# A change to a kernel

A Trainium2 kernel in raw Bass. Each change is traced through the code before it is run; then its result is given, and at the end why.

## The inputs

From the reference program:

~~~python
kernel_name = 'mk_macaron_d1_jaxref_r8_0c277a'
_drawn_inputs = setup_inputs
def setup_inputs(seed: int=0):
    np.random.seed(seed)
    _w = jnp.asarray
    def _L0_attn_setup():
        import jax, jax.numpy as jnp
        import numpy as np
        DIM_HEAD = 128
        HEADS = 16
        SCALE = DIM_HEAD ** (-0.5)
        def rotate_half(t):
            x1, x2 = jnp.split(t, 2, axis=-1)
            return jnp.concatenate((-x2, x1), axis=-1)
        def apply_rope(pos, t):
            return t * jnp.cos(pos) + rotate_half(t) * jnp.sin(pos)
        key = jax.random.key(seed)
        k0, k1, k2, k3 = jax.random.split(key, 4)
        b, n, dim = (2, 256, 256)
        inner = HEADS * DIM_HEAD
        return {'x': jax.random.normal(k0, (b, n, dim), jnp.float32), 'Wq': jax.random.normal(k1, (dim, inner), jnp.float32) * 0.02, 'Wkv': jax.random.normal(k2, (dim, 2 * DIM_HEAD), jnp.float32) * 0.02, 'Wout': jax.random.normal(k3, (inner, dim), jnp.float32) * 0.02}
    _L0_attn_in = _L0_attn_setup()
    def _L0_ffn_setup():
        import jax, jax.numpy as jnp
        import numpy as np
        B, S, H = (2, 256, 256)
        E, K, F = (32, 4, 176)
        FS = 704
        EPS = 1e-06
        CAP = 128
        key = jax.random.key(seed)
        ks = jax.random.split(key, 10)
        s = 0.02
        return {'hidden_states': jax.random.normal(ks[0], (B, S, H), jnp.float32), 'w_norm': 1.0 + 0.02 * jax.random.normal(ks[1], (H,), jnp.float32), 'w_router': s * jax.random.normal(ks[2], (H, E), jnp.float32), 'w_gate': s * jax.random.normal(ks[3], (E, H, F), jnp.float32), 'w_up': s * jax.random.normal(ks[4], (E, H, F), jnp.float32), 'w_down': s * jax.random.normal(ks[5], (E, F, H), jnp.float32), 'sw_gate': s * jax.random.normal(ks[6], (H, FS), jnp.float32), 'sw_up': s * jax.random.normal(ks[7], (H, FS), jnp.float32), 'sw_down': s * jax.random.normal(ks[8], (FS, H), jnp.float32), 'w_shared_gate': s * jax.random.normal(ks[9], (H, 1), jnp.float32)}
    _L0_ffn_in = _L0_ffn_setup()
    _d = {'L0_attn_x': _L0_attn_in['x'], 'L0_attn_Wq': _L0_attn_in['Wq'], 'L0_attn_Wkv': _L0_attn_in['Wkv'], 'L0_attn_Wout': _L0_attn_in['Wout'], 'L0_ffn_w_norm': _L0_ffn_in['w_norm'], 'L0_ffn_w_router': _L0_ffn_in['w_router'], 'L0_ffn_w_gate': _L0_ffn_in['w_gate'], 'L0_ffn_w_up': _L0_ffn_in['w_up'], 'L0_ffn_w_down': _L0_ffn_in['w_down'], 'L0_ffn_sw_gate': _L0_ffn_in['sw_gate'], 'L0_ffn_sw_up': _L0_ffn_in['sw_up'], 'L0_ffn_sw_down': _L0_ffn_in['sw_down'], 'L0_ffn_w_shared_gate': _L0_ffn_in['w_shared_gate']}
    _x0 = _d['L0_attn_x']
    _d['L0_attn_x'] = jax.random.normal(jax.random.fold_in(jax.random.key(seed), 1), (2, 1024, 256), dtype=_x0.dtype)
    del _x0
    return _d
def setup_inputs(seed=0):
    import zlib
    import numpy as np
    out = dict(_drawn_inputs(seed))
    spreads = {}
    factors = {'L0_attn_Wq': 8.0,
     'L0_attn_Wkv': 3.587,
     'L0_attn_Wout': 3.387,
     'L0_ffn_w_norm': 8.0,
     'L0_ffn_w_router': 8.0,
     'L0_ffn_w_gate': 8.0,
     'L0_ffn_w_up': 8.0,
     'L0_ffn_w_down': 8.0,
     'L0_ffn_sw_gate': 6.951,
     'L0_ffn_sw_up': 6.852,
     'L0_ffn_sw_down': 6.84,
     'L0_ffn_w_shared_gate': 8.0}
    for name, (base, spread) in spreads.items():
        noise = np.random.default_rng([zlib.crc32(name.encode()), seed]).standard_normal(out[name].shape)
        drawn = base * np.exp(spread * noise) if base else spread * noise
        out[name] = jnp.asarray(drawn.astype(out[name].dtype))
    for name, factor in factors.items():
        out[name] = (out[name] * factor).astype(out[name].dtype)
    return out
~~~

## The kernel

This version passes the check below. Parts that the changes do not touch are left out, as marked.

~~~python
from contextlib import ExitStack
import numpy as np
import concourse.bass as bass
from concourse import mybir
F32 = mybir.dt.float32
F32R = mybir.dt.float32r
F16 = mybir.dt.float16
BF16 = mybir.dt.bfloat16
U32 = mybir.dt.uint32
ALU = mybir.AluOpType
ACT = mybir.ActivationFunctionType
AX = mybir.AxisListType.X
P = 128
BATCH, SEQ, D = 2, 1024, 256
NT = BATCH * SEQ // P
DC = D // P
BLK = 4
NB = NT // BLK
# ... lines 19 to 24 stand in the diff
FT = -(-FS // P)
HEADS, DH = 16, 128
HG = 4
# ... lines 28 to 33 stand in the diff
W_LOADS = 4
MASKED = -3e38
EXP_ZERO = -87.3
FAR = 65536.0
MAGIC = 12582912.0
EG, AS, BS = 16, 8, 16
CONST = {}
# ... lines 41 to 47 left out
def constants():
    c = np.zeros((P, CONST_COLS), np.float32)
    def put(name, value):
        at, n = CONST[name]
# ... lines 52 to 66 left out
def one(i):
    return bass.ds(i, 1)
class Chain:
    def __init__(self, eng, sem):
        self.eng, self.sem, self.base, self.n = eng, sem, 0, 0
    def link(self, ins):
        self.n += 1
        ins.then_inc(self.sem, 1)
        self.eng.wait_ge(self.sem, self.base + self.n)
# ... lines 76 to 82 left out
    (w_hi, w_lo), (x_hi, x_lo) = w, x
    nc.tensor.matmul(out, w_hi, x_hi, start=start, stop=False)
    nc.tensor.matmul(out, w_hi, x_lo, start=False, stop=False)
    return nc.tensor.matmul(out, w_lo, x_hi, start=False, stop=stop)
def ffn(nc, layer, env):
    ctx = ExitStack()
    def sb(name, shape, dt):
        return ctx.enter_context(nc.sbuf_tensor(f"{name}_{layer}", shape, dt))
    semaphores = []
    def sem(name):
        semaphores.append(nc.alloc_semaphore(name=f"{name}_{layer}"))
        return semaphores[-1]
    with ctx:
        x, const, bank = env["x"], env["const"], env["bank"]
        ident, ones_b, before_b = env["ident"], env["ones_b"], env["before_b"]
        w_norm, w_route = env["w_norm"], env["w_route"]
        xr_dram, y_dram = env["xr_dram"], env["y_dram"]
# ... lines 100 to 108 stand in the diff
        rstd = sb("rstd", [P, NT], F32)
        shift = sb("shift", [P, NT], F32)
        msq = sb("msq", [P, NT], F32)
        rrms = sb("rrms", [P, NT], F32)
        logitsT = [sb(f"logitsT{k}", [E + 1, BLK * P], F32) for k in range(2)]
# ... lines 114 to 117 left out
        probs = sb("probs", [P, NT, E], F32)
# ... lines 119 to 126 left out
        wk = sb("wk", [P, NT, TOPK], F32)
# ... lines 128 to 144 left out
        ws_gate = [sb(f"ws_gate{k}", [P, DC, FT * P], F32R) for k in range(2)]
        ws_up = [sb(f"ws_up{k}", [P, DC, FT * P], F32R) for k in range(2)]
        ws_down = [sb(f"ws_down{k}", [P, FT, D], F32R) for k in range(2)]
        s_gate = [sb(f"s_gate{k}", [P, SBT], F32) for k in range(2)]
        s_upc = [sb(f"s_upc{k}", [P, SBT], F32) for k in range(2)]
# ... lines 150 to 157 stand in the diff
        e_hid = [table_own[:, :, :, :].rearrange("p g e b -> p (g e b)")[:, k * FE:(k + 1) * FE] for k in range(2)]
        e_hidT = [s_sum[k][0:FH, :].rearrange("p (c t) -> p c t", c=2) for k in range(2)]
        ye = [hot_a[:, 4 * k:4 * k + 4, :, :].rearrange("p t e a -> p (t e a)").bitcast(F32) for k in range(4)]
        back = [xr[0][:, :, :], xr[1][:, :, :], xTf[:, :, :].rearrange("p c (a d) -> p (c a) d", d=D),
                onehot[:, :, :, :].rearrange("p t k e -> p (t k e)").bitcast(F32).rearrange("p (k d) -> p k d", k=TOPK)]
# ... lines 163 to 165 left out
        LAST = FS - (FT - 1) * P
        def col(name):
            at, n = CONST[name]
            return const[:, at:at + n]
        names = ("moments mv_ready ve_ready rstd_ready msq_ready rrms_ready pool_own h_ready xr_ready xr_turned xTf_ready "
# ... lines 171 to 177 stand in the diff
        we_in = [sem(f"we_in{k}") for k in range(2)]
        xe_in = [sem(f"xe_in{k}") for k in range(4)]
        ye_out = [sem(f"ye_out{k}") for k in range(4)]
        back_in = [sem(f"back_in{k}") for k in range(4)]
        def load_pair(sp, pair, k):
# ... lines 183 to 185 left out
            for q in range(2):
                sp.dma_start(we_gu[k][:, q, :, 0, :], g[one(pair), :, q].rearrange("n p c f -> (n p) c f")).then_inc(we_in[k], 16)
                sp.dma_start(we_gu[k][:, q, :, 1, :], u[one(pair), :, q].rearrange("n p c f -> (n p) c f")).then_inc(we_in[k], 16)
                sp.dma_start(we_down[0:FH, k, q], d[one(pair), :, q].rearrange("n p c f -> (n p) c f")).then_inc(we_in[k], 16)
        block = ctx.enter_context(nc.Block())
        @block.sync
        def _(sp):
# ... lines 193 to 207 left out
            sp.wait_ge(s["tableT_ready"], 2)
            for a in range(AS):
                sp.dma_start(source[a * BS:(a + 1) * BS, :], tableT[:, a, :]).then_inc(s["source_ready"], 16)
            y_rows = y_dram.rearrange("(e c) d -> e c d", c=CAP)
            def store_y(e, k):
                sp.wait_ge(s["ye_ready"], e + 3)
                sp.dma_start(y_rows[one(e)].rearrange("e c d -> (e c) d"), ye[k]).then_inc(ye_out[k], 16)
            with sp.Fori(0, E // 4 - 1) as it:
                for q in range(4):
                    store_y(it * 4 + q, q)
                    if q % 2:
                        sp.wait_ge(s["y_done"], it * 4 + q + 1)
# ... lines 220 to 225 stand in the diff
                    sp.wait_ge(s["out_ready"], t + 1)
                    sp.dma_start(out_rows[one(t)].rearrange("n p d -> (n p) d"),
                                 x[:, one(t), :].rearrange("p n d -> p (n d)")).then_inc(s["out_done"], 16)
                sp.wait_ge(s["out_done"], 16 * NT)
            for k in range(4):
                sp.wait_ge(ye_out[k], 16 * E // 4 + 16)
        @block.gpsimd
        def _(pool):
            if layer == 0:
                make_tables(nc, pool, env)
            nc.gpsimd.memset(half_p[:, :], -0.5).then_inc(s["pool_own"], 1)
            for w in (ws_gate, ws_up):
                for k in range(2):
                    nc.gpsimd.memset(w[k][:, :, FS:].bitcast(F32), 0.0).then_inc(s["ws_zero"], 1)
# ... lines 240 to 247 left out
                    nc.gpsimd.tensor_tensor(rstd[:, b], ve[:, b], half_p[:, b], ALU.pow).then_inc(s["rstd_ready"], 1)
# ... lines 249 to 260 left out
                nc.gpsimd.tensor_tensor(w[1][p, c, f], raw[p, c, f], w[0][p, c, f].bitcast(F32), ALU.subtract).then_inc(s["ws_ready"], 1)
# ... lines 262 to 265 left out
                    nc.gpsimd.tensor_tensor(s_val[n % 2][:, :], s_gate[n % 2][:, :], s_upc[n % 2][:, :], ALU.mult).then_inc(s["s_val_ready"], 1)
# ... lines 267 to 273 left out
                    nc.gpsimd.tensor_tensor(h[:, t, :], h[:, t, :], s_sum[t % 2][:, :], ALU.add).then_inc(s["so_used"], 1)
# ... lines 275 to 301 left out
        def _(act):
# ... lines 303 to 361 left out
            with act.Fori(0, E // 4) as it:
# ... lines 363 to 366 left out
                for q in range(4):
# ... lines 368 to 370 left out
                    nc.scalar.activation(e_gate[q % 2][:, :], bank(2 + q % 2)[:, 0:FE], ACT.Silu).then_inc(s["e_act"], 1)
                    act.wait_ge(s["e_hid_turned"], it * 4 + q + 1)
                    nc.scalar.copy(e_hidT[q % 2][:, :, :], bank(6 + q % 2)[0:FH, 0:2 * P].rearrange("p (c t) -> p c t", c=2)).then_inc(s["e_hidT_ready"], 1)
# ... lines 374 to 376 left out
        def _(dve):
            own = Chain(dve, s["dve_own"])
            link = own.link
            dve.sem_inc(s["e_hid_ready"], 2)
            dve.sem_inc(s["ye_ready"], 2)
            def moments(blk):
# ... lines 383 to 391 stand in the diff
                nc.vector.tensor_scalar(ve[:, b], mv[:, b, 1], LN_EPS, None, ALU.add).then_inc(s["ve_ready"], 1)
            def mean_squares(blk):
                b = slice(blk * BLK, (blk + 1) * BLK)
                dve.wait_ge(s["rstd_ready"], blk + 1)
                link(nc.vector.tensor_tensor(msq[:, b], mv[:, b, 1], rstd[:, b], ALU.mult))
                nc.vector.scalar_tensor_tensor(shift[:, b], mv[:, b, 0], -1.0, rstd[:, b], ALU.mult, ALU.mult)
                link(nc.vector.tensor_tensor(msq[:, b], msq[:, b], rstd[:, b], ALU.mult))
                nc.vector.tensor_scalar(msq[:, b], msq[:, b], RMS_EPS, None, ALU.add).then_inc(s["msq_ready"], 1)
            def rows(blk):
                dve.wait_ge(s["rrms_ready"], blk + 1)
                if layer == 0 and blk == 0:
                    dve.wait_ge(env["w_in"], 16 * W_LOADS)
                if blk >= 2:
                    dve.wait_ge(s["xr_turned"], DC * (blk - 1))
                    dve.wait_ge(xr_saved[blk % 2], 16 * (blk // 2))
                for q in range(BLK):
                    t = blk * BLK + q
                    dve.wait_ge(s["h_ready"], t + 1)
                    nc.vector.scalar_tensor_tensor(xr[blk % 2][:, q, :], h[:, t, :], rrms[:, t:t + 1], w_norm[:, :],
                                                   ALU.mult, ALU.mult).then_inc(s["xr_ready"], 1)
            def turned(blk):
# ... lines 413 to 500 left out
            with dve.Fori(0, E // 4) as it:
                def rows_out(q):
# ... lines 503 to 505 left out
                    nc.vector.tensor_copy(ye[q], bank(4 + q % 2)[:, 0:D]).then_inc(s["ye_ready"], 1)
                for q in range(4):
                    e = it * 4 + q
                    dve.wait_ge(s["e_act"], e + 1)
                    nc.vector.tensor_tensor(e_hid[q % 2][:, :], bank(2 + q % 2)[:, FE:2 * FE], e_gate[q % 2][:, :],
                                            ALU.mult).then_inc(s["e_hid_ready"], 1)
# ... lines 512 to 514 left out
            def late_hidden(blk, f):
                n = blk * FT + f
                dve.wait_ge(s["sg_act"], n + 1)
                nc.vector.tensor_tensor(s_val[n % 2][:, :], bank(2 + n % 4)[:, SBT:2 * SBT], s_gate[n % 2][:, :],
                                        ALU.mult).then_inc(s["s_val_ready"], 1)
# ... lines 520 to 556 stand in the diff
                pe.wait_ge(env["w_in"], 16 * W_LOADS)
                pe.wait_ge(env["tables_ready"], 4)
            for blk in range(NB):
                pe.wait_ge(s["xr_ready"], BLK * (blk + 1))
# ... lines 561 to 634 left out
            with pe.Fori(0, E // 4) as it:
                def turn(q):
# ... lines 637 to 683 left out
def attention(nc, env):
    ctx = ExitStack()
    def sb(name, shape, dt):
        return ctx.enter_context(nc.sbuf_tensor(f"a_{name}", shape, dt))
    def two(name, shape):
        return [sb(f"{name}_{part}", shape, F32R) for part in ("hi", "lo")]
    with ctx:
        x, const, bank, dram = env["x"], env["const"], env["bank"], env["dram"]
        ident, ident_b, mask_b = env["ident"], env["ident_b"], env["mask_b"]
        def table(name):
            at, n = CONST[name]
            return const[:, at:at + n].rearrange("p (t d) -> p t d", t=QT)
        cos, sin, cos_scaled = table("cos"), table("sin"), table("cos_scaled")
# ... lines 697 to 703 stand in the diff
        rstd = sb("rstd", [P, NT], F32)
        shift = sb("shift", [P, NT], F32)
        xnT = two("xnT", [P, DC, SEQ])
        k_sin = sb("k_sin", [P, DH], F32)
        k_cos = sb("k_cos", [P, DH], F32)
# ... lines 709 to 711 left out
        q_cos = sb("q_cos", [P, HG, DH], F32)
        q_sin = sb("q_sin", [P, HG, DH], F32)
        q_rot = sb("q_rot", [P, HG, DH], F32)
        xn = [q_rot[:, 2 * k:2 * k + 2, :].rearrange("p h d -> p (h d)") for k in range(2)]
        qT = [two(f"qT{k}", [P, HG, P]) for k in range(2)]
# ... lines 717 to 730 stand in the diff
        s = {n: ctx.enter_context(nc.semaphore(f"a_{n}")) for n in names}
        def group_count(i):
            return -(-(i + 1) // 4)
        turned = np.cumsum([0] + [group_count(n // (HG * HG)) for n in range(UNITS * HG)]).tolist()
        TURNED = turned[-1]
        NH = UNITS * HG
        def score(n):
            return bank(n % 4) if n // (HG * HG) < 4 else env["bank2"](2 * (n % 2))
        def scores_held(n):
            return 4 if n // (HG * HG) < 4 else 2
# ... lines 741 to 768 stand in the diff
                    if b or u:
                        pool.wait_ge(s["q_turned"], b * UNITS + u)
                    nc.gpsimd.tensor_tensor(q_rot[:, :, :], q_cos[:, :, :], q_sin[:, :, :], ALU.add).then_inc(s["q_rotated"], 1)
                rotate(0)
                for u in range(UNITS):
                    keys = (u // HG + 1) * P
                    for j in range(HG):
                        n = u * HG + j
                        k = n % RING
                        pool.wait_ge(s["weight_ready"], b * NH + (n + 1))
                        nc.gpsimd.tensor_scalar(probs[:, k, 0:keys], probs[:, k, 0:keys], weight[:, k:k + 1], 1.0,
                                                ALU.mult, ALU.mult).then_inc(s["probs_ready"], 1)
                        if j == 0 and u + 1 < UNITS:
                            rotate(u + 1)
# ... lines 783 to 788 stand in the diff
                    nc.scalar.copy(kT[0][:, i * P:(i + 1) * P], bank(i % 2)[:, 0:P]).then_inc(s["kT_hi"], 1)
                for i in range(QT):
                    act.wait_ge(s["xn_turned"], b * QT + (i + 1))
                    nc.scalar.copy(xnT[0][:, :, i * P:(i + 1) * P], bank(4 + i % 2)[:, 0:DC * P].rearrange("p (c t) -> p c t", c=DC))\
                        .then_inc(s["xnT_hi"], 1)
                    if i >= 1:
                        act.wait_ge(s["kv_done"], b * QT + i)
                        nc.scalar.copy(v[0][:, i - 1, :], bank(7 - i % 2)[:, DH:2 * DH]).then_inc(s["v_hi"], 1)
# ... lines 797 to 799 left out
                nc.scalar.copy(v[0][:, QT - 1, :], bank(7)[:, DH:2 * DH]).then_inc(s["v_hi"], 1)
                turned_keys(QT - 2)
                turned_keys(QT - 1)
# ... lines 803 to 831 stand in the diff
                        act.wait_ge(s["o_done"], b * UNITS + (w + 1))
                        if w >= 2:
                            act.wait_ge(s["a_done"], b * UNITS + (w - 1))
                        nc.scalar.copy(oT[w % 2][0][:, :, :], bank(7).rearrange("p (h t) -> p h t", h=HG)).then_inc(s["oT_hi"], 1)
        @block.vector
        def _(dve):
            own = Chain(dve, s["dve_own"])
# ... lines 839 to 852 stand in the diff
                def rows(i):
                    return x[:, one(b * QT + i), :].rearrange("p n d -> p (n d)")
                def low(out, src, high):
                    return nc.vector.tensor_tensor(out, src, high.bitcast(F32), ALU.subtract)
                def parts(src, a_cos, a_sin, i, heads, cos, scale):
# ... lines 858 to 864 left out
                def turned_input(i):
                    dve.wait_ge(s["xnT_hi"], b * QT + (i + 1))
                    at = slice(i * P, (i + 1) * P)
                    low(xnT[1][:, :, at], bank(4 + i % 2)[:, 0:DC * P].rearrange("p (c t) -> p c t", c=DC),
                        xnT[0][:, :, at]).then_inc(s["xnT_ready"], 1)
                def turned_keys(i):
                    dve.wait_ge(s["kT_hi"], b * QT + (i + 1))
                    at = slice(i * P, (i + 1) * P)
# ... lines 873 to 901 left out
                def query_parts(u):
                    dve.wait_ge(s["q_done"], b * UNITS + (u + 1))
                    dve.wait_ge(s["q_rotated"], b * UNITS + (u + 1))
                    parts(bank(6), q_cos[:, :, :], q_sin[:, :, :], u // HG, HG, cos_scaled, SCALE).then_inc(s["q_parts"], 1)
                def queries(u):
                    dve.wait_ge(s["qT_hi"], b * UNITS + (u + 1))
                    low(qT[u % 2][1][:, :, :], bank(6).rearrange("p (h t) -> p h t", h=HG), qT[u % 2][0][:, :, :]).then_inc(s["qT_ready"], 1)
                def normal(n):
# ... lines 910 to 958 stand in the diff
                    pe.wait_ge(s["xnT_ready"], b * QT + (i + 1))
                    if i >= 2:
                        pe.wait_ge(s["kv_read"], b * QT + (i - 1))
                    at = slice(i * P, (i + 1) * P)
# ... lines 963 to 985 left out
                def project_queries(u):
# ... lines 987 to 991 left out
                    at, heads = slice(i * P, (i + 1) * P), slice(g * HG * DH, (g + 1) * HG * DH)
# ... lines 993 to 996 left out
                def turn_queries(u):
# ... lines 998 to 1001 left out
                def scores(u, j):
                    i, n = u // HG, u * HG + j
                    if j == 0:
                        pe.wait_ge(s["qT_ready"], b * UNITS + (u + 1))
                    if n == 0:
                        pe.wait_ge(s["kT_ready"], b * QT + QT)
                    if n >= scores_held(n):
                        pe.wait_ge(s["exp_done"], b * NH + (n - scores_held(n) + 1))
                    keys = (i + 1) * P
                    for at in range(0, keys, 512):
                        end = max(min(keys, at + 512), at + 256)
                        split_matmul(nc, score(n)[:, at:end], (qT[u % 2][0][:, j, :], qT[u % 2][1][:, j, :]),
                                     (kT[0][:, at:end], kT[1][:, at:end]), True, end < keys)
                    nc.tensor.matmul(score(n)[:, i * P:keys], ident_b, mask_b, start=False, stop=True).then_inc(s["s_done"], 1)
                def turn_probs(u, j):
                    i, n = u // HG, u * HG + j
                    pe.wait_ge(s["probs_ready"], b * NH + (n + 1))
                    for g in range(group_count(i)):
                        at = turned[n] + g
                        if at >= 2:
                            pe.wait_ge(s["pT_ready"], b * TURNED + at)
                        for m in range(4 * g, min(4 * g + 4, i + 1)):
                            ins = nc.tensor.transpose(bank(4 + at % 2)[:, (m - 4 * g) * P:(m - 4 * g + 1) * P],
                                                      probs[:, n % RING, m * P:(m + 1) * P], ident)
                        ins.then_inc(s["p_turned"], 1)
                def values(u):
                    i = u // HG
                    pe.wait_ge(s["pT_ready"], b * TURNED + (turned[(u + 1) * HG] + 1))
                    if u:
                        pe.wait_ge(s["x_ready"], b * UNITS + (u + 1))
                    for m in range(i + 1):
                        ins = split_matmul(nc, bank(7), (v[0][:, m, :], v[1][:, m, :]),
                                           (pT[0][:, m, :, :], pT[1][:, m, :, :]), m == 0, m == i)
                    ins.then_inc(s["o_done"], 1)
# ... lines 1036 to 1061 stand in the diff
                project(UNITS - 1)
def load_all(sp, env):
    dram = env["dram"]
    rows = dram["x"].rearrange("(n t p) d -> n p t d", p=P, t=BLK)
    for blk in range(NB):
        sp.dma_start(env["x"][:, blk * BLK:(blk + 1) * BLK, :], rows[blk]).then_inc(env["x_in"][blk], 16)
# ... lines 1068 to 1072 left out
    ):
        sp.dma_start(dst, src, allow_slow_non_contiguous=True).then_inc(env["w_in"], 16)
def make_tables(nc, pool, env):
    nc.gpsimd.memset(env["ones_b"], 1.0).then_inc(env["tables_ready"], 1)
    pool.wait_ge(env["w_in"], 16 * W_LOADS)
    for dst, src in (("before_b", "before"), ("ident_b", "ident"), ("mask_b", "mask")):
        at, n = CONST[src]
        nc.gpsimd.tensor_copy(env[dst], env["const"][:, at:at + n]).then_inc(env["tables_ready"], 1)
def macaron(nc, dram):
    with ExitStack() as ctx:
        def sb(name, shape, dt=F32):
            return ctx.enter_context(nc.sbuf_tensor(name, shape, dt))
        const = sb("const", [P, CONST_COLS])
        ps = ctx.enter_context(nc.psum_tensor("ps", [P, 8 * 512], F32))
        env = {
            "dram": dram,
            "x": sb("x", [P, NT, D]),
            "const": const,
# ... lines 1091 to 1104 stand in the diff
        nc.all_engine_barrier()
        attention(nc, env)
        ffn(nc, 1, env)
INPUTS = ("attn_x", "attn_Wq", "attn_Wkv", "attn_Wout", "ffn_w_norm", "ffn_w_router", "ffn_w_gate", "ffn_w_up",
          "ffn_w_down", "ffn_sw_gate", "ffn_sw_up", "ffn_sw_down", "ffn_w_shared_gate")
def kernel(**inputs):
# ... lines 1111 to 1116 left out
    dram = {}
    for name, a in arrays.items():
        dram[name.split("_", 2)[-1]] = nc.dram_tensor(name, a.shape, mybir.dt.from_np(a.dtype), kind="ExternalInput").ap()
    dram["out"] = nc.dram_tensor("out", (BATCH * SEQ, D), F32, kind="ExternalOutput").ap()
# ... lines 1121 to 1123 left out
~~~

## The check

Each version is built for the chip and then run in the instruction-level simulator with its race detector on. The run must end, and the outputs must be finite and agree with the reference within bounds. A version can fail by a data race, a semaphore race, a deadlock, NaN or inf, wrong values, a read of memory that it has not written, or a refusal by the build. The simulator fills memory that was never written with NaN and refuses most reads of bytes that still belong to an earlier tile. The race detector takes semaphore waits and drains, with what follows from them, as order. Queue order serves between TensorE's matmuls and transposes, except in the row-tile case below; on another engine it does not order a compute instruction's write after an earlier compute instruction's read, whatever the distance. It also counts as data races, when nothing orders them, two engines on one PSUM bank and 32-partition quadrant, reads included; two matmuls from different row tiles of one tiling mode into one bank and quadrant; and two Pool instructions in which different Q7 cores both read or both write the same 16 partitions, the cores being counted from each operand's start partition. A wait on an engine's compute instruction covers its earlier compute instructions. Most reads of SBUF or PSUM bytes last written under another tensor's name are refused, padding included.

## Change 1, to the kernel above

~~~diff
--- before.py
+++ after.py
@@ -19,6 +19,7 @@
 SBT = 256
 SB = NT * P // SBT
 EARLY = 3
+LAG = 8
 E, TOPK, FE, CAP = 32, 4, 176, 128
 FH = FE // 2
 FS = 704
@@ -28,6 +29,8 @@
 SCALE = DH ** -0.5
 QT = SEQ // P
 UNITS = QT * HEADS // HG
+STEPS = (("turn", 0), ("scores", 0), ("project_queries",), ("turn", 1), ("scores", 1), ("turn", 2), ("project",),
+         ("turn", 3), ("scores", 2), ("turn_queries",), ("scores", 3))
 HALF = DH // 2
 RING = HG + 2
 LN_EPS, RMS_EPS = 1e-5, 1e-6
@@ -100,9 +103,11 @@
         dram = env["dram"]
         h = sb("h", [P, NT, D], F32)
         xT = [sb(f"xT{k}", [P, DC, NT * P], F32R) for k in range(2)]
-        xTf = sb("xTf", [P, DC, BLK * P], F32)
+        place = env["place"]
+        GU, DOWN = 4 * DC * FE, 8 * D
+        xTf = place[:, 2 * GU + DOWN:2 * GU + DOWN + DC * BLK * P].rearrange("p (c t) -> p c t", c=DC)
         xr = [sb(f"xr{k}", [P, BLK, D], F32) for k in range(2)]
-        stats = sb("stats", [P, NT, 6], F32)
+        stats = env["stats"]
         mv = sb("mv", [P, NT, 2], F32)
         half_p = sb("half_p", [P, NT], F32)
         ve = sb("ve", [P, NT], F32)
@@ -150,8 +155,8 @@
         s_val = [sb(f"s_val{k}", [P, SBT], F32) for k in range(2)]
         s_hid = [sb(f"s_hid{k}", [P, FT, SBT], F32R) for k in range(2)]
         s_sum = [sb(f"s_sum{k}", [P, D], F32) for k in range(2)]
-        we_gu = [sb(f"we_gu{k}", [P, 2, DC, 2, FE], F32) for k in range(2)]
-        we_down = sb("we_down", [P, 2, 2, 2, D], F32)
+        we_gu = [place[:, k * GU:(k + 1) * GU].rearrange("p (e c g f) -> p e c g f", e=2, c=DC, g=2) for k in range(2)]
+        we_down = place[:, 2 * GU:2 * GU + DOWN].rearrange("p (k e c d) -> p k e c d", k=2, e=2, c=2)
         xe = [sb(f"xe{k}", [P, D], F32) for k in range(4)]
         xeT = [s_upc[k][:, :].rearrange("p (c t) -> p c t", c=DC) for k in range(2)]
         e_gate = [key[:, :, :].rearrange("p t e -> p (t e)")[:, k * FE:(k + 1) * FE] for k in range(2)]
@@ -171,7 +176,7 @@
                  "xT_hi xT_lo xTf_used "
                  "rT_done rT_copied r_done r_copied diff_ready val_ready exps_ready sig_ready chosen_ready pos_done "
                  "hots_ready table_done table_ready tableT_done tableT_ready source_ready slots_ready "
-                 "ws_in ws_zero ws_ready sg_done sg_act su_copied s_val_ready s_hi s_lo so_done so_copied so_used back_used out_ready "
+                 "ws_in ws_zero ws_ready sg_done sg_act su_copied s_val_ready s_hi s_lo so_done so_copied so_used row_added back_used out_ready "
                  "xeT_turned xeT_ready gu_done e_act e_hid_ready e_hid_turned e_hidT_ready y_done ye_ready dve_own out_done").split()
         s = {n: sem(n) for n in names}
         xr_saved = [sem(f"xr_saved{k}") for k in range(2)]
@@ -220,6 +225,10 @@
                         load_pair(sp, it * 2 + q // 2 + 2, q // 2)
             for q in range(4):
                 store_y(E - 4 + q, q)
+            if layer == 0:
+                sp.wait_ge(s["y_done"], E)
+                sp.dma_start(env["raw_kv"], dram["Wkv"].rearrange("(c p) f -> p c f", p=P)).then_inc(env["kv_in"], 16)
+                sp.dma_start(env["raw_q"], dram["Wq"].rearrange("(c p) f -> p c f", p=P)).then_inc(env["q_in"], 16)
             if layer == 1:
                 out_rows = dram["out"].rearrange("(n p) d -> n p d", p=P)
                 with sp.Fori(0, NT) as t:
@@ -383,9 +392,9 @@
                 b = slice(blk * BLK, (blk + 1) * BLK)
                 if layer == 0:
                     dve.wait_ge(env["x_in"][blk], 16)
-                for t in range(blk * BLK, (blk + 1) * BLK):
-                    ins = nc.vector.bn_stats(stats[:, t, :], x[:, t, :])
-                link(ins)
+                    for t in range(blk * BLK, (blk + 1) * BLK):
+                        ins = nc.vector.bn_stats(stats[:, t, :], x[:, t, :])
+                    link(ins)
                 for t in range(blk * BLK, (blk + 1) * BLK):
                     ins = nc.vector.bn_aggr(mv[:, t, :], stats[:, t, :])
                 link(ins)
@@ -520,37 +529,59 @@
                 dve.wait_ge(s["s_hi"], n + 1)
                 nc.vector.tensor_tensor(s_hid[1][:, f, :], s_val[n % 2][:, :], s_hid[0][:, f, :].bitcast(F32),
                                         ALU.subtract).then_inc(s["s_lo"], 1)
-            def late_out(blk):
+            def combine(n):
+                t, j = divmod(n, TOPK)
+                if j == 0:
+                    dve.wait_ge(back_in[t % 4], 16 * TOPK * (t // 4 + 1))
+                else:
+                    dve.wait_ge(s["row_added"], n - t)
+                ins = nc.vector.scalar_tensor_tensor(h[:, t, :], back[t % 4][:, j, :], wk[:, t, j:j + 1], h[:, t, :], ALU.mult, ALU.add)
+                ins.then_inc(s["row_added" if j < TOPK - 1 else "back_used"], 1)
+            def close(t):
+                nc.vector.scalar_tensor_tensor(x[:, t, :], h[:, t, :], 0.5, x[:, t, :], ALU.mult, ALU.add).then_inc(s["out_ready"], 1)
+            def moments_of(t, closed):
+                if layer == 0:
+                    dve.wait_ge(s["out_ready"], closed)
+                    nc.vector.bn_stats(stats[:, t, :], x[:, t, :])
+            dve.wait_ge(s["so_used"], EARLY * (SBT // P))
+            n, closed, summed = -LAG, 0, EARLY * (SBT // P)
+            def step():
+                nonlocal n
+                if 0 <= n < NT * TOPK:
+                    combine(n)
+                n += 1
+            def close_all():
+                nonlocal closed
+                first = closed
+                while closed < summed and (closed + 1) * TOPK <= n:
+                    dve.wait_ge(s["back_used"], closed + 1)
+                    close(closed)
+                    closed += 1
+                for t in range(first, closed):
+                    moments_of(t, t + 1)
+            for blk in range(EARLY, SB):
+                for f in range(FT):
+                    m = blk * FT + f
+                    dve.wait_ge(s["sg_act"], m + 1)
+                    nc.vector.tensor_tensor(s_val[m % 2][:, :], bank(2 + m % 4)[:, SBT:2 * SBT], s_gate[m % 2][:, :],
+                                            ALU.mult).then_inc(s["s_val_ready"], 1)
+                    step()
+                    dve.wait_ge(s["s_hi"], m + 1)
+                    nc.vector.tensor_tensor(s_hid[1][:, f, :], s_val[m % 2][:, :], s_hid[0][:, f, :].bitcast(F32),
+                                            ALU.subtract).then_inc(s["s_lo"], 1)
+                    step()
                 for q in range(SBT // P):
                     t = blk * (SBT // P) + q
                     dve.wait_ge(s["so_done"], t + 1)
                     nc.vector.scalar_tensor_tensor(h[:, t, :], bank(6 + t % 2)[:, 0:D], sig[:, t:t + 1], h[:, t, :],
                                                    ALU.mult, ALU.add).then_inc(s["so_used"], 1)
-            def combine(t, summed):
-                k = t % 4
-                dve.wait_ge(s["so_used"], summed)
-                dve.wait_ge(back_in[k], 16 * TOPK * (t // 4 + 1))
-                for j in range(TOPK):
-                    ins = nc.vector.scalar_tensor_tensor(h[:, t, :], back[k][:, j, :], wk[:, t, j:j + 1], h[:, t, :], ALU.mult, ALU.add)
-                    if j < TOPK - 1:
-                        link(ins)
-                ins.then_inc(s["back_used"], 1)
-                dve.wait_ge(s["back_used"], t + 1)
-                nc.vector.scalar_tensor_tensor(x[:, t, :], h[:, t, :], 0.5, x[:, t, :], ALU.mult, ALU.add).then_inc(s["out_ready"], 1)
-            t = 0
-            for blk in range(EARLY, SB):
-                for f in range(FT):
-                    late_hidden(blk, f)
-                    if f in (2, 5) and t < blk * (SBT // P):
-                        combine(t, blk * (SBT // P))
-                        t += 1
-                late_out(blk)
-                if blk % 2 == 0 and t < blk * (SBT // P):
-                    combine(t, blk * (SBT // P))
-                    t += 1
-            while t < NT:
-                combine(t, NT)
-                t += 1
+                    step()
+                    dve.wait_ge(s["so_used"], t + 1)
+                    summed += 1
+                close_all()
+            while closed < NT:
+                step()
+                close_all()
         @block.tensor
         def _(pe):
             if layer == 0:
@@ -697,7 +728,7 @@
         w_q = two("w_q", [P, DC, HEADS * DH])
         w_kv = two("w_kv", [P, DC, 2 * DH])
         w_out = two("w_out", [P, HEADS, D])
-        stats = sb("stats", [P, NT, 6], F32)
+        stats = env["stats"]
         mv = sb("mv", [P, NT, 2], F32)
         half_p = sb("half_p", [P, NT], F32)
         ve = sb("ve", [P, NT], F32)
@@ -717,14 +748,15 @@
         peak = sb("peak", [P, RING], F32)
         total = sb("total", [P, RING], F32)
         weight = sb("weight", [P, RING], F32)
-        probs = sb("probs", [P, RING, SEQ], F32)
+        probs = env["place"][:, :].rearrange("p (k t) -> p k t", k=RING)
         pT = two("pT", [P, QT, HG, P])
         oT = [two(f"oT{k}", [P, HG, P]) for k in range(2)]
-        raw_q = probs[:, 0:4, :].rearrange("p a b -> p (a b)").rearrange("p (c f) -> p c f", c=DC)
-        raw_outs = [probs[:, 2 * k:2 * k + 2, :].rearrange("p a b -> p (a b)").rearrange("p (h f) -> p h f", h=HEADS // 2)
-                    for k in (2, 0)]
-        raw_kv = q_cos[:, :, :].rearrange("p h d -> p (h d)").rearrange("p (c f) -> p c f", c=DC)
-        names = ("kv_in q_in out_in0 out_in1 moments ve_ready rstd_ready dve_own half_ready own_split w_split xn_ready xn_turned xnT_hi "
+        SLOT_HEADS = 3
+        out_slots = [(k, slice(k * SLOT_HEADS, min((k + 1) * SLOT_HEADS, HEADS))) for k in range(-(-HEADS // SLOT_HEADS))]
+        def raw_out(k, heads):
+            n = heads.stop - heads.start
+            return probs[:, k, 2 * P:2 * P + n * D].rearrange("p (h f) -> p h f", h=n)
+        names = ("out_in kv_split ve_ready rstd_ready dve_own half_ready w_hi w_lo out_hi out_split xn_ready xn_turned xnT_hi "
                  "xnT_ready kv_done v_hi v_ready kv_read k_rot_ready k_turned kT_hi kT_ready q_done q_parts q_rotated q_turned "
                  "qT_hi qT_ready s_done max_ready exp_done weight_ready probs_ready p_turned pT_hi pT_ready o_done oT_hi oT_ready "
                  "a_done x_ready").split()
@@ -741,28 +773,27 @@
         block = ctx.enter_context(nc.Block())
         @block.sync
         def _(sp):
-            sp.dma_start(raw_kv, dram["Wkv"].rearrange("(c p) f -> p c f", p=P)).then_inc(s["kv_in"], 16)
-            sp.dma_start(raw_q, dram["Wq"].rearrange("(c p) f -> p c f", p=P)).then_inc(s["q_in"], 16)
-            wout = dram["Wout"].rearrange("(n c p) f -> n p c f", n=2, p=P)
-            for k in range(2):
-                if k:
-                    sp.wait_ge(s["w_split"], 2)
-                sp.dma_start(raw_outs[k], wout[k]).then_inc(s[f"out_in{k}"], 16)
+            sp.wait_ge(s["w_lo"], DC)
+            wout = dram["Wout"].rearrange("(c p) f -> p c f", p=P)
+            for k, heads in out_slots:
+                sp.dma_start(raw_out(k, heads), wout[:, heads, :]).then_inc(s["out_in"], 16)
         @block.gpsimd
         def _(pool):
             pool.sem_inc(s["q_rotated"], 1)
             nc.gpsimd.memset(half_p[:, :], -0.5).then_inc(s["half_ready"], 1)
-            for n, (loaded, w, r, raw) in enumerate((("kv_in", w_kv, slice(0, DC), raw_kv), ("q_in", w_q, slice(0, DC), raw_q),
-                                                     ("out_in0", w_out, slice(0, HEADS // 2), raw_outs[0]),
-                                                     ("out_in1", w_out, slice(HEADS // 2, HEADS), raw_outs[1]))):
-                if n == 1:
-                    pool.wait_ge(s["half_ready"], 1)
-                    pool.wait_ge(s["ve_ready"], 1)
-                    nc.gpsimd.tensor_tensor(rstd[:, :], ve[:, :], half_p[:, :], ALU.pow).then_inc(s["rstd_ready"], 1)
-                pool.wait_ge(s[loaded], 16)
-                nc.gpsimd.tensor_copy(w[0][:, r, :], raw).then_inc(s["own_split"], 1)
-                pool.wait_ge(s["own_split"], n + 1)
-                nc.gpsimd.tensor_tensor(w[1][:, r, :], raw, w[0][:, r, :].bitcast(F32), ALU.subtract).then_inc(s["w_split"], 1)
+            pool.wait_ge(s["half_ready"], 1)
+            pool.wait_ge(s["ve_ready"], 1)
+            nc.gpsimd.tensor_tensor(rstd[:, :], ve[:, :], half_p[:, :], ALU.pow).then_inc(s["rstd_ready"], 1)
+            for c in range(DC):
+                pool.wait_ge(s["w_hi"], c + 1)
+                nc.gpsimd.tensor_tensor(w_q[1][:, c, :], env["raw_q"][:, c, :], w_q[0][:, c, :].bitcast(F32), ALU.subtract).then_inc(s["w_lo"], 1)
+            pool.wait_ge(s["out_in"], 16 * len(out_slots))
+            for k, heads in out_slots:
+                nc.gpsimd.tensor_scalar(w_out[0][:, heads, :], raw_out(k, heads), 1.0, 1.0, ALU.mult, ALU.mult).then_inc(s["out_hi"], 1)
+            for k, heads in out_slots:
+                pool.wait_ge(s["out_hi"], k + 1)
+                nc.gpsimd.tensor_tensor(w_out[1][:, heads, :], raw_out(k, heads), w_out[0][:, heads, :].bitcast(F32),
+                                        ALU.subtract).then_inc(s["out_split"], 1)
             for b in range(BATCH):
                 def rotate(u):
                     pool.wait_ge(s["q_parts"], b * UNITS + (u + 1))
@@ -783,6 +814,9 @@
         @block.scalar
         def _(act):
             act.sem_inc(s["pT_hi"], 1)
+            for c in range(DC):
+                act.wait_ge(env["q_in"], 16)
+                nc.scalar.copy(w_q[0][:, c, :], env["raw_q"][:, c, :]).then_inc(s["w_hi"], 1)
             with act.Fori(0, BATCH) as b:
                 def turned_keys(i):
                     act.wait_ge(s["k_turned"], b * QT + (i + 1))
@@ -803,29 +837,33 @@
                 def queries(u):
                     act.wait_ge(s["q_turned"], b * UNITS + (u + 1))
                     nc.scalar.copy(qT[u % 2][0][:, :, :], bank(6).rearrange("p (h t) -> p h t", h=HG)).then_inc(s["qT_hi"], 1)
+                def turned_probs(u, j):
+                    i, n = u // HG, u * HG + j
+                    for g in range(group_count(i)):
+                        m = min(4, i + 1 - 4 * g)
+                        at = turned[n] + g
+                        act.wait_ge(s["p_turned"], b * TURNED + (at + 1))
+                        nc.scalar.copy(pT[0][:, 4 * g:4 * g + m, j, :],
+                                       bank(4 + at % 2)[:, 0:m * P].rearrange("p (m t) -> p m t", m=m)).then_inc(s["pT_hi"], 1)
+                def exponentials(u, j):
+                    n = u * HG + j
+                    k = n % RING
+                    keys = (u // HG + 1) * P
+                    act.wait_ge(s["max_ready"], b * NH + (n + 1))
+                    if u == 2 * HG and j == 0:
+                        act.wait_ge(s["out_split"], len(out_slots))
+                    if n >= RING:
+                        act.wait_ge(s["p_turned"], b * TURNED + turned[n - RING + 1])
+                    nc.scalar.activation(probs[:, k, 0:keys], score(n)[:, 0:keys], ACT.Exp, bias=peak[:, k:k + 1],
+                                         accum_out=total[:, k:k + 1]).then_inc(s["exp_done"], 1)
                 queries(0)
-                act.wait_ge(s["w_split"], 4)
                 for u in range(UNITS + 1):
-                    for j in range(HG):
-                        if u:
-                            n = (u - 1) * HG + j
-                            i = (u - 1) // HG
-                            for g in range(group_count(i)):
-                                m = min(4, i + 1 - 4 * g)
-                                at = turned[n] + g
-                                act.wait_ge(s["p_turned"], b * TURNED + (at + 1))
-                                nc.scalar.copy(pT[0][:, 4 * g:4 * g + m, j, :],
-                                               bank(4 + at % 2)[:, 0:m * P].rearrange("p (m t) -> p m t", m=m)).then_inc(s["pT_hi"], 1)
-                        if u < UNITS:
-                            n = u * HG + j
-                            k = n % RING
-                            keys = (u // HG + 1) * P
-                            act.wait_ge(s["max_ready"], b * NH + (n + 1))
-                            if n >= RING:
-                                act.wait_ge(s["p_turned"], b * TURNED + turned[n - RING + 1])
-                            nc.scalar.activation(probs[:, k, 0:keys], score(n)[:, 0:keys], ACT.Exp, bias=peak[:, k:k + 1],
-                                                 accum_out=total[:, k:k + 1]).then_inc(s["exp_done"], 1)
-                        if j == 2 and u + 1 < UNITS:
+                    for step in STEPS:
+                        if step[0] == "turn" and u:
+                            turned_probs(u - 1, step[1])
+                        if step[0] == "scores" and u < UNITS:
+                            exponentials(u, step[1])
+                        if step[0] == "turn_queries" and u + 1 < UNITS:
                             queries(u + 1)
                     if u:
                         w = u - 1
@@ -839,14 +877,13 @@
             link = own.link
             dve.sem_inc(s["x_ready"], 1)
             dve.sem_inc(s["pT_ready"], 1)
-            with dve.Fori(0, NT) as t:
-                nc.vector.bn_stats(stats[:, one(t), :].rearrange("p n d -> p (n d)"),
-                                   x[:, one(t), :].rearrange("p n d -> p (n d)")).then_inc(s["moments"], 1)
-            dve.wait_ge(s["moments"], NT)
             for t in range(NT):
                 ins = nc.vector.bn_aggr(mv[:, t, :], stats[:, t, :])
             link(ins)
             nc.vector.tensor_scalar(ve[:, :], mv[:, :, 1], LN_EPS, None, ALU.add).then_inc(s["ve_ready"], 1)
+            dve.wait_ge(env["kv_in"], 16)
+            link(nc.vector.tensor_copy(w_kv[0][:, :, :], env["raw_kv"]))
+            nc.vector.tensor_tensor(w_kv[1][:, :, :], env["raw_kv"], w_kv[0][:, :, :].bitcast(F32), ALU.subtract).then_inc(s["kv_split"], 1)
             dve.wait_ge(s["rstd_ready"], 1)
             link(nc.vector.scalar_tensor_tensor(shift[:, :], mv[:, :, 0], -1.0, rstd[:, :], ALU.mult, ALU.mult))
             with dve.Fori(0, BATCH) as b:
@@ -910,49 +947,52 @@
                     k = n % RING
                     dve.wait_ge(s["exp_done"], b * NH + (n + 1))
                     nc.vector.reciprocal(weight[:, k:k + 1], total[:, k:k + 1]).then_inc(s["weight_ready"], 1)
+                def turned_probs(u, j):
+                    i, n = u // HG, u * HG + j
+                    for g in range(group_count(i)):
+                        m = min(4, i + 1 - 4 * g)
+                        at = turned[n] + g
+                        dve.wait_ge(s["pT_hi"], b * TURNED + (at + 2))
+                        low(pT[1][:, 4 * g:4 * g + m, j, :], bank(4 + at % 2)[:, 0:m * P].rearrange("p (m t) -> p m t", m=m),
+                            pT[0][:, 4 * g:4 * g + m, j, :]).then_inc(s["pT_ready"], 1)
+                def maximum(u, j):
+                    n = u * HG + j
+                    k = n % RING
+                    dve.wait_ge(s["s_done"], b * NH + (n + 1))
+                    nc.vector.reduce_max(peak[:, k:k + 1], score(n)[:, 0:(u // HG + 1) * P], axis=AX, negate=True).then_inc(s["max_ready"], 1)
+                    if j:
+                        normal(n - 1)
+                def add_to_x(u):
+                    dve.wait_ge(s["a_done"], b * UNITS + (u + 1))
+                    nc.vector.tensor_tensor(rows(u // HG), bank(7)[:, 0:D], rows(u // HG), ALU.add).then_inc(s["x_ready"], 1)
+                    dve.wait_ge(s["x_ready"], b * UNITS + (u + 2))
+                    if u % HG == HG - 1:
+                        nc.vector.bn_stats(stats[:, one(b * QT + u // HG), :].rearrange("p n d -> p (n d)"), rows(u // HG))
                 query_parts(0)
                 queries(0)
                 for u in range(UNITS + 1):
-                    for j in range(HG):
-                        if u:
-                            n = (u - 1) * HG + j
-                            i = (u - 1) // HG
-                            for g in range(group_count(i)):
-                                m = min(4, i + 1 - 4 * g)
-                                at = turned[n] + g
-                                dve.wait_ge(s["pT_hi"], b * TURNED + (at + 2))
-                                low(pT[1][:, 4 * g:4 * g + m, j, :], bank(4 + at % 2)[:, 0:m * P].rearrange("p (m t) -> p m t", m=m),
-                                    pT[0][:, 4 * g:4 * g + m, j, :]).then_inc(s["pT_ready"], 1)
-                        if u < UNITS:
-                            keys = (u // HG + 1) * P
-                            n = u * HG + j
-                            k = n % RING
-                            dve.wait_ge(s["s_done"], b * NH + (n + 1))
-                            nc.vector.reduce_max(peak[:, k:k + 1], score(n)[:, 0:keys], axis=AX, negate=True).then_inc(s["max_ready"], 1)
-                            if j:
-                                normal(n - 1)
-                            if j == 1 and u + 1 < UNITS:
-                                query_parts(u + 1)
-                            if j == 2 and u + 1 < UNITS:
-                                queries(u + 1)
-                        if j == 2 and u >= 2:
-                            w = u - 2
-                            dve.wait_ge(s["a_done"], b * UNITS + (w + 1))
-                            nc.vector.tensor_tensor(rows(w // HG), bank(7)[:, 0:D], rows(w // HG), ALU.add).then_inc(s["x_ready"], 1)
-                            dve.wait_ge(s["x_ready"], b * UNITS + (w + 2))
+                    for step in STEPS:
+                        if step[0] == "turn" and u:
+                            turned_probs(u - 1, step[1])
+                        if step[0] == "scores" and u < UNITS:
+                            maximum(u, step[1])
+                        if step == ("scores", 0) and u + 1 < UNITS:
+                            query_parts(u + 1)
+                        if step[0] == "turn_queries" and u + 1 < UNITS:
+                            queries(u + 1)
+                        if step == ("turn", 3) and u >= 2:
+                            add_to_x(u - 2)
                     if u < UNITS:
                         normal(u * HG + HG - 1)
                     if u:
                         dve.wait_ge(s["oT_hi"], b * UNITS + u)
                         low(oT[(u - 1) % 2][1][:, :, :], bank(7).rearrange("p (h t) -> p h t", h=HG),
                             oT[(u - 1) % 2][0][:, :, :]).then_inc(s["oT_ready"], 1)
-                w = UNITS - 1
-                dve.wait_ge(s["a_done"], b * UNITS + (w + 1))
-                nc.vector.tensor_tensor(rows(w // HG), bank(7)[:, 0:D], rows(w // HG), ALU.add).then_inc(s["x_ready"], 1)
+                add_to_x(UNITS - 1)
         @block.tensor
         def _(pe):
             with pe.Fori(0, BATCH) as b:
-                pe.wait_ge(s["w_split"], 1)
+                pe.wait_ge(s["kv_split"], 1)
                 pe.wait_ge(s["pT_ready"], b * TURNED + 1)
                 pe.wait_ge(s["x_ready"], b * UNITS + 1)
                 def key_value(i):
@@ -1036,26 +1076,26 @@
                 def project(u):
                     pe.wait_ge(s["oT_ready"], b * UNITS + (u + 1))
                     if u == 0:
-                        pe.wait_ge(s["w_split"], 4)
+                        pe.wait_ge(s["out_split"], len(out_slots))
                     for j in range(HG):
                         hd = u % HG * HG + j
                         ins = split_matmul(nc, bank(7)[:, 0:D], (oT[u % 2][0][:, j, :], oT[u % 2][1][:, j, :]),
                                            (w_out[0][:, hd, :], w_out[1][:, hd, :]), j == 0, j == HG - 1)
                     ins.then_inc(s["a_done"], 1)
-                pe.wait_ge(s["w_split"], 2)
+                pe.wait_ge(s["w_lo"], DC)
                 project_queries(0)
                 turn_queries(0)
                 for u in range(UNITS + 1):
-                    for j in range(HG):
-                        if u:
-                            turn_probs(u - 1, j)
-                        if u < UNITS:
-                            scores(u, j)
-                        if j == 0 and u + 1 < UNITS:
+                    for step in STEPS:
+                        if step[0] == "turn" and u:
+                            turn_probs(u - 1, step[1])
+                        if step[0] == "scores" and u < UNITS:
+                            scores(u, step[1])
+                        if step[0] == "project_queries" and u + 1 < UNITS:
                             project_queries(u + 1)
-                        if j == 1 and u >= 2:
+                        if step[0] == "project" and u >= 2:
                             project(u - 2)
-                        if j == 2 and u + 1 < UNITS:
+                        if step[0] == "turn_queries" and u + 1 < UNITS:
                             turn_queries(u + 1)
                     if u:
                         values(u - 1)
@@ -1091,14 +1131,18 @@
             "bank": lambda k: ps[:, k * 512:(k + 1) * 512],
             "bank2": lambda k: ps[:, k * 512:(k + 2) * 512],
             "ident": const[:, 0:P],
+            "stats": sb("stats", [P, NT, 6]),
+            "place": sb("place", [P, RING * SEQ]),
             "w_norm": sb("w_norm", [P, D]),
             "w_route": sb("w_route", [P, DC, E + 1]),
             "xr_dram": nc.dram_tensor("xr_rows", [NT * P, D], F32, kind="Internal").ap(),
             "y_dram": nc.dram_tensor("expert_rows", [E * CAP, D], F32, kind="Internal").ap(),
             "x_in": [ctx.enter_context(nc.semaphore(f"x_in{k}")) for k in range(NB)],
         }
-        for n in ("w_in", "tables_ready"):
+        for n in ("w_in", "tables_ready", "kv_in", "q_in"):
             env[n] = ctx.enter_context(nc.semaphore(n))
+        env["raw_q"] = env["place"][:, 0:DC * HEADS * DH].rearrange("p (c f) -> p c f", c=DC)
+        env["raw_kv"] = env["place"][:, DC * HEADS * DH:DC * (HEADS + 2) * DH].rearrange("p (c f) -> p c f", c=DC)
         for n in ("ones_b", "before_b", "ident_b", "mask_b"):
             env[n] = sb(n, [P, P], BF16)[:, :]
         nc.clear_and_free_semaphores(ffn(nc, 0, env))
~~~

### Trace

1. Hunks, in order.
- - `LAG`, `STEPS`: a countdown and one step order used by attention's ACT, DVE and PE.
- ffn buffers: `xTf`, `we_gu`, `we_down` become slices of `env["place"]`; `stats` becomes `env["stats"]`.
- `row_added`: new ffn semaphore.
- ffn SP: after `y_done` reaches E, layer 0 loads `raw_kv` and `raw_q` into `place`.
- ffn `moments`: `bn_stats` only in layer 0.
- ffn DVE tail: `combine`, `close`, `moments_of`, `step`; touches h, x, stats, `back`.
- attention buffers: `stats` and `probs` come from env; `out_slots`, `raw_out`; semaphores `out_in`, `kv_split`, `w_hi`, `w_lo`, `out_hi`, `out_split`.
- attention SP, Pool, ACT: the weight split is divided among engines.
- attention ACT, DVE, PE loops: follow `STEPS`; DVE also splits `w_kv` and runs `bn_stats` on finished rows.
- macaron: allocates `stats`, `place`, `kv_in`, `q_in`, `raw_q`, `raw_kv`.

2. Layout of `place`, in fp32 columns. It has 6*1024 = 6144. In ffn, GU = 4*2*176 = 1408, so `we_gu` covers 0:1408 and 1408:2816, `we_down` covers 2816:4864, and `xTf` covers 4864:5888. All fit. `raw_q` takes 2*16*128 = 4096 columns, 0:4096, and `raw_kv` takes 4096:4608. All carry one tensor's name, so the check on names is not met. ffn grows by 24576 - (4096 + 11264 + 8192) = 1024 bytes, while attention exchanges `probs` for `place` at equal size. The ffn total cannot be formed from the printed lines.

3. Does the early load in layer 0 overwrite weights still in use? SP does `sp.wait_ge(s["y_done"], E)`, the count of the last expert's down product on PE. The Trainium skill's TensorE page says matmuls start and complete in program order, so the reads of `we_gu` and `we_down` by earlier products are covered. `raw_kv` ends at 4608, below `xTf` at 4864, so `back[2]` in `xTf` stays intact for `combine`. Closed.

4. ffn tail counts. n starts at -8 and each late block takes 2*6 + 2 = 14 steps, so after blocks 3 to 7 n is 6, 20, 34, 48, 62. At the start `so_used` is waited to 6, and `summed` grows by 2 a block: 8, 10, 12, 14, 16. In block 3 n stays below 6, thus t is at most 1; in block 7 t reaches 15 with n = 60, 61. Row 15's sum into h occurs at q=1, while n = 60 is taken at q=0's `step()`. Is h[15] then combined before `so_used` for t=15? The two are additions to h[:, 15, :]. At q=0 (t=14), before the first step of the pair, n is 62 - 2 = 60, so `combine(60)` is t=15, j=0, ahead of the shared expert's addition of row 15. Addition order does not change the value beyond rounding, but the q=1 addition reads h[15] after `combine(60)` wrote it. Between them stand `dve.wait_ge(s["so_used"], t + 1)` with t = 14, which was incremented before `combine(60)`, and then `so_done` for row 15. Neither waits for `combine(60)`'s `row_added`. That would be a same-engine read after write without a semaphore, and the Trainium skill's VectorE page says the DRAIN does not make this safe. It needs the next step to confirm n.

5. Recount of block 7. Before block 7 n = -8 + 4*14 = 48. Its twelve hidden steps execute n = 48 to 59, leaving 60. q=0 executes `combine(60)` with `t, j = divmod(60, 4)` = (15, 0). q=1 then runs `scalar_tensor_tensor(h[:, 15, :], bank(7)..., h[:, 15, :])`. So the recount agrees: h[15] is written by `combine(60)` with `row_added`, and read and written again by the q=1 instruction with no wait on that `row_added`. `combine(61)` at q=1's step waits `row_added` 46, which follows the q=1 instruction. Does `so_done` order it? It comes from PE, which the printed lines do not show waiting on `row_added`. This is a possible data race in layer 0.

6. Rest of the tail. `row_added` before (t, j) is 3t + j, equal to n - t, so the wait is reachable. `close` waits `back_used`, and `moments_of` waits `out_ready`. The final loop runs until n passes 64. `while closed < summed and (closed + 1) * TOPK <= n` closes rows only after their fourth addition. These close.

7. Attention weights. SP does `sp.wait_ge(s["w_lo"], DC)` and then loads six slots: `raw_out(k, heads)` is `probs[:, k, 256:256 + n*256]`, n = 3 for k = 0 to 4 and 1 for k = 5. Slot 4 starts at 4096, so its load writes 4352:5120. `raw_kv` is 4096:4608, so its second half, 4352:4608, is overwritten. Who still reads it? DVE: `link(nc.vector.tensor_copy(w_kv[0][:, :, :], env["raw_kv"]))` and the subtract that increments `kv_split`. Is that before `w_lo` = 2? `w_lo` comes from Pool, which waits `half_ready`, `ve_ready` and `w_hi`. `ve_ready` is DVE's instruction before the `raw_kv` copy. `w_hi` comes from ACT, which waits only `env["q_in"]`. Nobody on that chain waits on `kv_split` or on `kv_in`. Only PE waits `kv_split`, and SP waits on nothing of PE.

8. The same overlap has a write pair: the `raw_kv` load and slot 4's load. The Trainium skill's DMA page states that two DMAs through one engine are not ordered and that completion needs the semaphore. SP has `q_in` only through ACT, but by that page each engine's increment lands after its earlier writes, so on the same queue and engines it covers the earlier `kv_in` load too. So only step 7's pair, the DVE reads and slot 4's load, is unordered on every schedule, although Pool's subtracts probably make the DVE reads earlier in time.

9. Other attention accesses. Exponentials up to u = 7 write columns 0:256 of a slot, outside `raw_out`; `u == 2 * HG` is the first with 384 keys and waits `out_split` 6. `raw_q` and the first half of `raw_kv` are released through PE's `w_lo` and `kv_split` waits. At the change of score banks, n = 64 on banks 0 and 1 waits for exponential 62, covering 60 and 61. The new order puts `turn` 3 before `scores` 2 on PE, ACT and DVE alike. Pool needs `weight_ready` for the previous unit's last head, given by `normal(u * HG + HG - 1)` before. No cycle appears.

10. `add_to_x` waits its own `x_ready` (u + 2, counting the initial 1) before `bn_stats`, so that read is ordered. `stats` was read by `bn_aggr`, whose last is linked.

11. Ranking: the unordered h[15] update in ffn's tail stands first in program order. The slot 4 load over `raw_kv` follows in attention and rests on wholly printed waits. Both are data races, so the forecast is a data race reported by the detector, with no build refusal or cycle visible ahead of it.

Verdict before the run: it fails with a data race (chance of passing: 5 in 100).

### Result

The version failed with a data race.

~~~text
RaceCondition: Single-core race (core 0)
READ(h_0) without proper synchronization with prior op WRITE(h_0) which is DVE instruction #365, but this READ is only synchronized with DVE instructions through #364.
Prior Instruction I-1664 : DVE TensorScalarPtr wait:S[row_added_0]>=45 out=[dt.float32@h_0_set+3584:[[4096, 128], [1, 256]]] in=[dt.float32@place_set+5632:[[6144, 128], [1, 256]], dt.float32@wk_0_set+59:[[64, 128], [1, 1]], dt.float32@h_0_set+3584:[[4096, 128], [1, 256]]] op0=AluOpType.mult reverse0=False op1=AluOpType.add reverse1=False apply_transpose=False is_tensor_scalar_addr=False is_scalar_tensor_tensor=True is_tensor_tensor_scan=False negate_second_output=False  update:S[back_used_0]++1
Current Instruction I-1666 : DVE TensorScalarPtr wait:S[so_done_0]>=15 out=[dt.float32@h_0_set+3584:[[4096, 128], [1, 256]]] in=[dt.float32@ps_set+3072:[[4096, 128], [1, 256]], dt.float32@sig_0_set+14:[[16, 128], [1, 1]], dt.float32@h_0_set+3584:[[4096, 128], [1, 256]]] op0=AluOpType.mult reverse0=False op1=AluOpType.add reverse1=False apply_transpose=False is_tensor_scalar_addr=False is_scalar_tensor_tensor=True is_tensor_tensor_scan=False negate_second_output=False  update:S[so_used_0]++1
~~~

## Trying a fix

Step 5 found this fault, though it named row 15. Offset 3584 is 14*256, row 14: #365 is `combine(59)`, waiting `row_added` 45, and the read follows only `so_done` 15. `combine` must not overtake `summed`. Step 7's unordered load over `raw_kv` also needs `kv_split`.

~~~diff
--- before.py
+++ after.py
@@ -548,5 +548,7 @@
             def step():
                 nonlocal n
-                if 0 <= n < NT * TOPK:
+                if n >= summed * TOPK:
+                    return
+                if n >= 0:
                     combine(n)
                 n += 1
@@ -775,4 +777,5 @@
         def _(sp):
             sp.wait_ge(s["w_lo"], DC)
+            sp.wait_ge(s["kv_split"], 1)
             wout = dram["Wout"].rearrange("(c p) f -> p c f", p=P)
             for k, heads in out_slots:
~~~

In block 7 the count stops at 56 until row 14's addition has been waited for, so every `combine` follows its row's `so_used`; n still reaches 64 and all 16 rows close. `kv_split` orders both reads of `raw_kv` and, through `kv_in`, its load before slot 4's load, without a cycle. The risk is a fault further on in attention or at a left-out line, since the first run stopped in layer 0. Chance of passing: 77 in 100.

The patched version passed the check.

The run confirms that the two hunks together pass the check; the patched version was not run on a chip, and no run tested the `kv_split` wait alone. The patch cures the fault. "`combine` must not overtake `summed`" is too strong: a wait on the `combine` before the row's addition would also order it. In block 7 it gives up five interleaved steps, n = 56 and later start at q = 1, and slot loads now wait for the `w_kv` split.

## Why change 1 failed

The deciding rule is the VectorE page's: the DRAIN does not make a same-engine read-after-write safe, so two additions into one row of `h` need a wait between them. On a chip the `so_done` wait may hide the error; the chip was not run. Formerly `t < blk * (SBT // P)` and the `so_used` wait kept `combine` on rows already summed.

The trace in hindsight. Steps 4 and 5 decided it: the cause is right, but the pair named is a sibling of the reported one. Step 11's "The unordered h[15] update in ffn's tail stands first in program order" is false: by step 5's own n = 48 to 59, the row 14 pair comes earlier. The h[15] pair is also unordered by the printed lines; the patched version puts both rows' additions ahead of `combine(60)`.

The second fault, the slot 4 load over `raw_kv` columns 4352:4608, holds by the printed waits. Neither run reported it, and the patched version removes it with `sp.wait_ge(s["kv_split"], 1)`. Step 5's remark on PE's `so_done` rested on left-out lines; the message settles that for row 14. Step 6's "until n passes 64" is off by one: the final loop ends with n at 64, which changes nothing in the argument.

To carry over. When a software-pipelined accumulation is interleaved with another addition into the same rows, run the countdown to the last block and check that every row the pipeline has reached is ordered with the other addition, even on one engine's queue.
